# Gather relay moved from single groups to pairs of groups: in-order counts, ring releases and the plan constants that feed them

A Trainium2 kernel in raw Bass, reviewed for correctness before it was run.

## The reference

~~~python
import numpy as np
import jax
import jax.numpy as jnp
def _softmax(x, axis=-1):
    return jax.nn.softmax(x, axis=axis)
def _gelu(x):
    return jax.nn.gelu(x, approximate=True)
def _silu(x):
    return jax.nn.silu(x)
def _sigmoid(x):
    return jax.nn.sigmoid(x)
def _layernorm(x, axis=-1, eps=1e-05):
    m = jnp.mean(x, axis=axis, keepdims=True)
    v = jnp.var(x, axis=axis, keepdims=True)
    return (x - m) / jnp.sqrt(v + eps)
def _scatter_add(tgt, idx, src, axis=0):
    return tgt.at[idx].add(src)
def _segment_sum(src, seg, n):
    return jax.ops.segment_sum(src, seg, n)
kernel_name = 'mk_gnn_preln_d2_gnn_r16_5e939a'
def setup_inputs(seed: int=0):
    np.random.seed(seed)
    _w = jnp.asarray
    def _rec_inputs():
        import jax
        import jax.numpy as jnp
        _gk = jax.random.key(seed)
        x = -0.0003713 + 1 * jax.random.normal(jax.random.fold_in(_gk, 1), (6250, 256), jnp.float32)
        _s = jax.random.randint(jax.random.fold_in(_gk, 2), (50000,), 0, 6250, jnp.int32)
        _d = jax.random.randint(jax.random.fold_in(_gk, 3), (50000,), 0, 6250, jnp.int32)
        _loop = jnp.arange(6250, dtype=jnp.int32)
        src = jnp.concatenate([_s, _d, _loop])
        dst = jnp.concatenate([_d, _s, _loop])
        _o = jnp.argsort(dst, stable=True)
        src = src[_o]
        dst = dst[_o]
        edge_type_8 = jax.random.randint(jax.random.fold_in(_gk, 13), (106250,), 0, 8, jnp.int32)
        return (x, src, dst, edge_type_8)
    x, src, dst, edge_type_8 = _rec_inputs()
    def _L0_gnn_setup():
        import jax, jax.numpy as jnp
        import numpy as np
        N, E, D, R, L = (3125, 15625, 256, 8, 3)
        key = jax.random.key(seed)
        k = jax.random.split(key, 7)
        scale = 1.0 / np.sqrt(D)
        x = jax.random.normal(k[0], (N, D), dtype=jnp.float32)
        edge_index = jax.random.randint(k[1], (2, E), 0, N, dtype=jnp.int64)
        edge_type = jax.random.randint(k[2], (E,), 0, R, dtype=jnp.int64)
        W_rel = jax.random.normal(k[3], (L, R, D, D), dtype=jnp.float32) * scale
        W_root = jax.random.normal(k[4], (L, D, D), dtype=jnp.float32) * scale
        bias = jax.random.normal(k[5], (L, D), dtype=jnp.float32) * 0.02
        return {'x': x, 'edge_index': edge_index, 'edge_type': edge_type, 'W_rel': W_rel, 'W_root': W_root, 'bias': bias}
    _L0_gnn_all = _L0_gnn_setup()
    _L0_gnn_in = {k: v for k, v in _L0_gnn_all.items() if k in ('W_rel', 'W_root', 'bias')}
    del _L0_gnn_all
    def _L1_gnn_setup():
        import jax, jax.numpy as jnp
        import numpy as np
        N_NODES = 6250
        N_EDGES = 200000
        IN_F = 256
        OUT_F = 256
        NEG_SLOPE = 0.2
        key = jax.random.key(seed)
        ks = jax.random.split(key, 8)
        x = jax.random.normal(ks[0], (N_NODES, IN_F), dtype=jnp.float32)
        Wv = jax.random.normal(ks[1], (IN_F, OUT_F), dtype=jnp.float32) / np.sqrt(IN_F)
        bv = jnp.zeros((OUT_F,), dtype=jnp.float32)
        wq = jax.random.normal(ks[2], (OUT_F,), dtype=jnp.float32) / np.sqrt(OUT_F)
        bq = jnp.zeros((), dtype=jnp.float32)
        wk = jax.random.normal(ks[3], (OUT_F,), dtype=jnp.float32) / np.sqrt(OUT_F)
        bk = jnp.zeros((), dtype=jnp.float32)
        src = jax.random.randint(ks[4], (N_EDGES,), 0, N_NODES, dtype=jnp.int32)
        dst = jax.random.randint(ks[5], (N_EDGES,), 0, N_NODES, dtype=jnp.int32)
        return {'x': x, 'Wv': Wv, 'bv': bv, 'wq': wq, 'bq': bq, 'wk': wk, 'bk': bk, 'src': src, 'dst': dst}
    _L1_gnn_all = _L1_gnn_setup()
    _L1_gnn_in = {k: v for k, v in _L1_gnn_all.items() if k in ('Wv', 'bv', 'wq', 'bq', 'wk', 'bk')}
    del _L1_gnn_all
    return {'x': x, 'src': src, 'dst': dst, 'edge_type_8': edge_type_8, 'L0_gnn_W_rel': _L0_gnn_in['W_rel'], 'L0_gnn_W_root': _L0_gnn_in['W_root'], 'L0_gnn_bias': _L0_gnn_in['bias'], 'L1_gnn_Wv': _L1_gnn_in['Wv'], 'L1_gnn_bv': _L1_gnn_in['bv'], 'L1_gnn_wq': _L1_gnn_in['wq'], 'L1_gnn_bq': _L1_gnn_in['bq'], 'L1_gnn_wk': _L1_gnn_in['wk'], 'L1_gnn_bk': _L1_gnn_in['bk']}
def reference(x, src, dst, edge_type_8, L0_gnn_W_rel, L0_gnn_W_root, L0_gnn_bias, L1_gnn_Wv, L1_gnn_bv, L1_gnn_wq, L1_gnn_bq, L1_gnn_wk, L1_gnn_bk):
    import jax
    import jax.numpy as jnp
    def _L0_gnn_ref(x, edge_index, edge_type, W_rel, W_root, bias):
        import jax, jax.numpy as jnp
        import numpy as np
        N, E, D, R, L = (3125, 15625, 256, 8, 3)
        src, dst = (edge_index[0], edge_index[1])
        n_layers = W_rel.shape[0]
        for l in range(n_layers):
            xr = jnp.einsum('nd,rde->rne', x, W_rel[l])
            msg = xr[edge_type, src]
            agg = jax.ops.segment_sum(msg, dst, num_segments=x.shape[0])
            x = jax.nn.relu(agg + x @ W_root[l] + bias[l])
        return x
    def _L1_gnn_ref(x, Wv, bv, wq, bq, wk, bk, src, dst):
        import jax, jax.numpy as jnp
        import numpy as np
        N_NODES = 6250
        N_EDGES = 200000
        IN_F = 256
        OUT_F = 256
        NEG_SLOPE = 0.2
        n = x.shape[0]
        h = x @ Wv + bv
        q = h @ wq + bq
        k = h @ wk + bk
        e = q[src] + k[dst]
        c = jnp.where(e > 0, e, NEG_SLOPE * e)
        m = jax.ops.segment_max(c, dst, num_segments=n)
        ex = jnp.exp(c - m[dst])
        s = jax.ops.segment_sum(ex, dst, num_segments=n)
        attn = ex / s[dst]
        msg = h[src] * attn[:, None]
        out = jax.ops.segment_sum(msg, dst, num_segments=n)
        return out
    edge_index = jnp.stack([src, dst])
    h = jnp.maximum(_layernorm(x, axis=-1), 0.0)
    x = x + _L0_gnn_ref(h, edge_index, edge_type_8, L0_gnn_W_rel, L0_gnn_W_root, L0_gnn_bias)
    h = jnp.maximum(_layernorm(x, axis=-1), 0.0)
    x = x + _L1_gnn_ref(h, L1_gnn_Wv, L1_gnn_bv, L1_gnn_wq, L1_gnn_bq, L1_gnn_wk, L1_gnn_bk, src, dst)
    return x
_drawn_inputs = setup_inputs
def setup_inputs(seed=0):
    import zlib
    import numpy as np
    out = dict(_drawn_inputs(seed))
    spreads = {'L1_gnn_bv': (0.0, 0.8)}
    factors = {'L0_gnn_bias': 8.0, 'L1_gnn_Wv': 4.965, 'L1_gnn_wq': 8.0, 'L1_gnn_wk': 8.0}
    for name, (base, spread) in spreads.items():
        noise = np.random.default_rng([zlib.crc32(name.encode()), seed]).standard_normal(out[name].shape)
        drawn = base * np.exp(spread * noise) if base else spread * noise
        out[name] = jnp.asarray(drawn.astype(out[name].dtype))
    for name, factor in factors.items():
        out[name] = (out[name] * factor).astype(out[name].dtype)
    return out
~~~

## The kernel before

This version passed the check below.

Parts that the change does not touch are left out, as marked.

~~~python
import numpy as np
import concourse.bass as bass
from concourse import mybir
from contextlib import ExitStack
F32 = mybir.dt.float32
I32 = mybir.dt.int32
ALU = mybir.AluOpType
ACT = mybir.ActivationFunctionType
AX = mybir.AxisListType
P = 128
EPS = 1e-5
SLOPE = 0.2
FAR = 1e30
LEAST_MAX = -1e29
def gnn_program(nc, x, src, dst, etype, w_rel, w_root, bias, wv, bv, wq, bq, wk, bk, out):
    N, D = x.shape
    E = src.shape[0]
    L, R = w_rel.shape[0], w_rel.shape[1]
    K = D // P
    NT = (N + P - 1) // P
    LAST = N - (NT - 1) * P
    PAIRS = NT // 2
    assert NT % 2 == 1 and D == K * P and R % 2 == 0
    USES = [PAIRS + 1, PAIRS]
    TROWS = NT * P * R
    HROW = D + 4
    TW = R * D
    RUN = -(-E // (16 * P)) * 16
    RUNS, RUN_TAIL = E // RUN, E % RUN
    LOOPS = -(-(N // P + 5) // 8) * 8
    KEPT = -(-(RUN - N // P + 5) // 8) * 8
    COUNT_BITS, PLACE_BITS, CODE_BITS = LOOPS.bit_length(), 8, 16
    PLACE_AT, CODE_AT = COUNT_BITS, COUNT_BITS + PLACE_BITS
    assert 0 < RUNS < P and LOOPS <= RUN and KEPT <= RUN and TROWS <= 1 << CODE_BITS and CODE_AT + CODE_BITS < 31
    NCH = KEPT
    KM = -(-NCH // P)
    COLS = KM * P
    FIRST_BLOCKS = (KM + 1) // 2
    GROUP = 4
    CH = -(-NCH // (2 * GROUP)) * 2 * GROUP
    GROUPS = CH // GROUP
    RINGS = 10
    RING = GROUP * RINGS
    MEAN = -(-(E - N) * P // N)
    SLOTS = -(-(MEAN + P) // P) + 1
    HELD = SLOTS + 1
    PIECES = -(-HELD // GROUP)
    LAG = 8
    AT_ONCE = 7
    RELEASES = GROUPS - RINGS
    HALF = GROUPS // 2
    STEP = min(SLOTS, (CH - SLOTS) // NT)
    FARB = -(-RUN // HELD)
    FAR_EDGES = FARB * HELD * P
    FAR_PAD = FAR_EDGES // P - RUN
    PLAN = -(-(SLOTS + PIECES) // 8) * 8
    BATCH = 16
    PARTED = 1
    assert SLOTS <= CH and HELD + 2 * GROUP <= RING and HALF <= P and NCH == CH <= COLS and 0 < FAR_PAD
    assert PIECES == -(-SLOTS // GROUP)
    assert (SLOTS + GROUP - 2) // GROUP + 1 <= LAG < RINGS and PIECES >= 3
    assert 1 < KM and FIRST_BLOCKS * P <= 512
    PAD_DST = 1e6
    RINGS_PAST = CH // RING
    def slots_of(c, end=HELD):
        return range(GROUP * c, min(GROUP * (c + 1), end))
    def gathered(c):
        return slots_of(c, SLOTS)
    def uses(g):
        return -(-(GROUPS - g) // RINGS)
    tables = [nc.dram_tensor(f"table{l}", (TROWS, D), F32, kind="Internal").ap() for l in range(L)]
    tables_by_node = [t.rearrange("(n r) d -> n (r d)", r=R) for t in tables]
    h_table = nc.dram_tensor("h_table", (NT * P, HROW), F32, kind="Internal").ap()
    features = nc.dram_tensor("features", (NT * P, K * P), F32, kind="Internal").ap()
    need_dram = nc.dram_tensor("need_dram", (GROUPS,), I32, kind="Internal").ap()
    kept_code = nc.dram_tensor("kept_code", (P * KEPT,), F32, kind="Internal").ap()
    kept_dst = nc.dram_tensor("kept_dst", (P * KEPT,), F32, kind="Internal").ap()
    far_lists = [nc.dram_tensor(f"far_{name}_list", (FAR_EDGES,), I32, kind="Internal").ap() for name in ("code", "src", "dst")]
    ctx = ExitStack()
    with ctx:
        def sb(name, shape, dt=F32):
            return ctx.enter_context(nc.sbuf_tensor(name, shape, dt))
        def sem(name):
            return ctx.enter_context(nc.semaphore(name))
        def sems(name, n):
            return [sem(f"{name}{k}") for k in range(n)]
        WIDTH = HELD * P
# ... lines 88 to 100 left out
        loop_node, loop_base, loop_kind = (sb(name, [P, LOOPS]) for name in ("loop_node", "loop_base", "loop_kind"))
        node_masks = sb("node_masks", [P, 2, GROUP, P])
        tile_kinds = sb("tile_kinds", [P, 2, GROUP, NT])
        sound = sb("sound", [P, 1])
        z = sb("z", [P, 2, D])
# ... lines 106 to 186 left out
        CREDIT = 1
        CONSTS = 10
        sum_ps = [ctx.enter_context(nc.psum_tensor(f"sum_ps{b}", [P, 512], F32)) for b in range(2)]
        turn_ps = ctx.enter_context(nc.psum_tensor("turn_ps", [P, K, P], F32))
        NB = R // 2 + 1
        bank = [ctx.enter_context(nc.psum_tensor(f"bank{q}", [P, 512], F32)) for q in range(NB)]
# ... lines 193 to 275 left out
        EDGE_LOADS = 8
        FAR_STORES = 6
        CHUNK_LOADS = 2 * (bool(KEPT // P) + bool(KEPT % P))
# ... lines 279 to 284 left out
        def bank_of_table(l, q):
            return tables_by_node[l][(NT - 1) * P:NT * P, 512 * q:512 * (q + 1)]
        def table_stored(l, b, uses):
            return 16 * (CREDIT + uses + (l * (R // 2 - 1) if b == (NT - 1) % 2 else 0))
        AT_MOST_GROUPS = (1 << GROUPS.bit_length()) - 1
        AT_MOST_PIECES = (1 << (NT * PIECES).bit_length()) - 1
# ... lines 291 to 314 left out
        SOME = min(9, NT // 2 | 1)
        LATER = (NT - SOME) // 2
        FIRST_CLOSING = 4 if PAIRS >= 20 else 1
        FIRST_STEP = 27 if PAIRS >= 20 else 2 * PAIRS
# ... lines 319 to 322 left out
        def before_layers_at(tile, steps):
# ... lines 324 to 326 left out
            for j in range(PAIRS + 1):
                if j < PAIRS and not at_tile(2 * j) and not at_tile(2 * j + 1):
                    continue
                if j > first:
# ... lines 331 to 340 left out
        def _(pool):
            pool.iota(node_row[:, :], [[1, P]], base=0, channel_multiplier=0,
                      allow_small_or_imprecise_dtypes=True).then_inc(consts_ready, 1)
            pool.iota(tile_base[:, :], [[P, NT + 1]], base=0, channel_multiplier=0,
                      allow_small_or_imprecise_dtypes=True).then_inc(consts_ready, 1)
            pool.iota(node_number[:, :], [[1, 1]], base=0, channel_multiplier=1,
                      allow_small_or_imprecise_dtypes=True).then_inc(consts_ready, 1)
            pool.memset(ident[:, :], 0.0).then_inc(prep_step, 1)
# ... lines 349 to 353 left out
            pool.wait_ge(prep_step, 1)
            pool.affine_select(out=ident[:, :], in_=ident[:, :], compare_op=ALU.not_equal, fill=1.0, base=0,
                               pattern=[[-1, P]], channel_multiplier=1).then_inc(consts_ready, 1)
            pool.memset(far_max[:, :], LEAST_MAX).then_inc(consts_ready, 1)
            pool.memset(far_sum[:, :], 1e-30).then_inc(consts_ready, 1)
# ... lines 359 to 366 left out
            step(pool.memset(pad_zero, 0))
            step(pool.memset(pad_dst, int(PAD_DST)))
            step(pool.memset(code_n, 0.0))
            step(pool.memset(dst_n, PAD_DST))
            step(pool.iota(chunk_id, [[P, KM]], base=0, channel_multiplier=1, allow_small_or_imprecise_dtypes=True))
            step(pool.tensor_scalar(last_node, tile_base[:, 0:NT], float(P - 1), None, ALU.add))
            step(pool.iota(away, [[STEP, NT]], base=0, channel_multiplier=0, allow_small_or_imprecise_dtypes=True))
            step(pool.memset(plan[:, :], 0))
            step(pool.iota(ring_starts, [[RING, RINGS_PAST]], base=RING, channel_multiplier=0,
                           allow_small_or_imprecise_dtypes=True))
            step(pool.iota(slot_number, [[1, SLOTS]], base=0, channel_multiplier=0,
                           allow_small_or_imprecise_dtypes=True))
            step(pool.iota(piece_end, [[GROUP, PIECES]], base=2 * GROUP - 1, channel_multiplier=0,
                           allow_small_or_imprecise_dtypes=True))
            step(pool.memset(piece_end[:, PIECES - 1:PIECES], float(SLOTS - 1 + GROUP)))
            step(pool.iota(limit, [[GROUP, 2]], base=GROUP - 1, channel_multiplier=2 * GROUP,
                           allow_small_or_imprecise_dtypes=True))
            step(pool.iota(five, [[PIECES, NT]], base=0, channel_multiplier=0, allow_small_or_imprecise_dtypes=True))
            pool.wait_ge(weights_loaded, weights_of(0))
            pool.wait_ge(x_some, 16)
            for to, of, first in ((dst_i, dst, 0), (next_i, dst, 1), (src_i, src, 0), (type_i, etype, 0)):
                rest = E - first - RUNS * RUN
                pool.dma_start(to[0:RUNS, :], of[first:first + RUNS * RUN].rearrange("(p e) -> p e", e=RUN)
                               ).then_inc(edges_loaded, 16)
                pool.dma_start(to[RUNS:RUNS + 1, 0:rest], of[first + RUNS * RUN:E].unsqueeze(0)).then_inc(edges_loaded, 16)
            pool.wait_ge(edges_loaded, 16 * EDGE_LOADS)
            for k, (whole, pad) in enumerate(((None, pad_zero), (src_i, pad_zero), (dst_i, pad_dst))):
                pool.dma_start(far_lists[k][RUN * P:FAR_EDGES].rearrange("(p e) -> p e", p=P), pad).then_inc(far_kept, 16)
                if k:
                    pool.dma_start(far_lists[k][0:RUN * P].rearrange("(p e) -> p e", e=RUN), whole).then_inc(far_kept, 16)
            step(pool.tensor_scalar(code_i, src_i, float(R), None, ALU.mult))
            pool.tensor_tensor(code_i, code_i, type_i, ALU.add).then_inc(coded, 1)
            pool.wait_ge(coded, 1)
# ... lines 400 to 426 left out
            step(pool.tensor_copy(empty_chunks, first_f[:, 0:1]))
            step(pool.tensor_scalar(first_f, first_f, empty_chunks[:, 0:1], float(CH - SLOTS), ALU.subtract, ALU.min))
            step(pool.tensor_tensor(other, per_chunk(chunk_id), per_tile(first_f), ALU.subtract))
            step(pool.tensor_scalar(outside, other, 0.0, None, ALU.is_lt))
            step(pool.tensor_scalar(other, other, float(SLOTS - 1), None, ALU.is_gt))
            step(pool.tensor_tensor(outside, outside, other, ALU.add))
            pool.tensor_tensor(meets, meets, outside, ALU.mult).then_inc(broken_marked, 1)
# ... lines 434 to 440 left out
            step(pool.tensor_copy(starts[:, :], first_f[0:1, :]))
            step(pool.tensor_scalar(extra_blocks[:, :], broken[0:1, :], float(FARB), None, ALU.mult))
            at_start = first_f[0:1, :]
            step(pool.tensor_tensor(passed, at_start.unsqueeze(2).to_broadcast([1, NT, RINGS_PAST]),
# ... lines 445 to 447 left out
            step(pool.tensor_tensor(piece_ends, at_start.unsqueeze(2).to_broadcast(by_piece),
                                    piece_end.unsqueeze(1).to_broadcast(by_piece), ALU.add))
            pool.tensor_copy(piece_ends_i, piece_ends).then_inc(plan_marked, 1)
            step(pool.tensor_tensor(past, limit.unsqueeze(2).to_broadcast(full_n),
                                    first_f[0:HALF, :].unsqueeze(1).to_broadcast(full_n), ALU.subtract))
# ... lines 453 to 455 left out
            for k in range(1, PIECES):
                step(pool.tensor_scalar(need_part, past, float(GROUP * k), None, ALU.is_ge))
                if k < PIECES - 1:
                    step(pool.tensor_tensor(need_sum, need_sum, need_part, ALU.add))
# ... lines 460 to 478 left out
            rounded = wraps.rearrange("p (t s) -> p t s", s=SLOTS)
            step(pool.tensor_scalar(rounds, rounds, -float(RING), None, ALU.mult))
            step(pool.tensor_tensor(rounds, rounds, at_start, ALU.add))
            step(pool.tensor_tensor(offsets, rounds.unsqueeze(2).to_broadcast(by_slot),
                                    slot_number.unsqueeze(1).to_broadcast(by_slot), ALU.add))
            step(pool.tensor_scalar(rounded, offsets, float(RING), -float(RING), ALU.is_ge, ALU.mult))
            step(pool.tensor_tensor(offsets, offsets, rounded, ALU.add))
            step(pool.tensor_scalar(plan_rows[:, :, 0:SLOTS], offsets, float(HROW), None, ALU.mult))
            pool.wait_ge(need_reduced, 1)
            step(pool.tensor_copy(need_i, need_f))
            pool.dma_start(need_dram.rearrange("(r j) -> r j", j=2), need_i).then_inc(need_kept, 16)
            pool.wait_ge(need_kept, 16)
            pool.dma_start(need[0:1, :], need_dram.unsqueeze(0)).then_inc(need_loaded, 16)
            pool.wait_ge(need_loaded, 16)
            pool.wait_ge(code_ready, 2)
            pool.wait_ge(far_kept, 16 * FAR_STORES)
            pool.memset(credit[:, 95:96], 0.0).then_inc(plan_ready, 1)
            load_extra_blocks(pool)
            def gather_pass(l, table, width):
                if l:
                    pool.wait_ge(in_order, l * GROUPS)
                for n in range(GROUPS):
                    if n >= RINGS:
                        pool.wait_ge(released, l * RELEASES + n - RINGS + 1)
                    for c in range(GROUP * n, GROUP * (n + 1)):
                        pool.indirect_dma_start(
                            slot(c % RING, width), None, table,
                            bass.IndirectOffsetOnAxis(ap=code[:, c:c + 1], axis=0)).then_inc(landed[n % RINGS], 16)
            def wait_tables(l):
                for b in range(2):
                    pool.wait_ge(stored[b], table_stored(l + 1, b, USES[b] * (l + 1)))
            def far_gather(k, number, listed, landed_here, indices, table, width):
                settle(pool, number + 1)
                pool.wait_ge(listed, number + 1)
                for to, of in ((far_index, indices), (far_dst, far_lists[2])):
                    pool.dma_start(to[:, :], of[bass.ds(k * (HELD * P), HELD * P)].rearrange("(s p) -> p s", p=P),
# ... lines 515 to 544 left out
        def _(sp):
            def load_first_weights(q):
                for k in range(K):
                    sp.dma_start(weights[:, k, 512 * q:512 * (q + 1)].rearrange("p (r e) -> p r e", e=D),
                                 w_rel[0, 512 // D * q:512 // D * (q + 1), k * P:(k + 1) * P, :].rearrange("r p e -> p r e")
                                 ).then_inc(first_weights[q], 16)
            def load_root_weights(l):
                for k in range(K):
                    to = weights[:, k, R * D:(R + 1) * D] if l else first_root[:, k, :]
                    sp.dma_start(to, w_root[l, k * P:(k + 1) * P, :]).then_inc(weights_loaded, 16)
                sp.dma_start(bias_row[:, :], bias[l:l + 1, :].to_broadcast([P, D])).then_inc(weights_loaded, 16)
            def load_weights(l):
                for k in range(K):
                    sp.dma_start(weights[:, k, 0:R * D].rearrange("p (r e) -> p r e", r=R),
                                 w_rel[l, :, k * P:(k + 1) * P, :].rearrange("r p e -> p r e")
                                 ).then_inc(weights_loaded, 16)
                load_root_weights(l)
            def store_table(i, use, b):
                for q in range(R // 2):
                    sp.wait_ge(evacuated[q], CREDIT + i + 1)
                sp.dma_start(tables_by_node[0][bass.ds(i * P, P), :], stage[:, b, :]).then_inc(stored[b], 16)
            def load_start(first, end, arrives):
                sp.dma_start(root[:, first:end, :], x[first * P:end * P, :].rearrange("(n p) d -> p n d", p=P)
                             ).then_inc(arrives, 16)
            def load_later(i, j, b, last=False):
                rows = LAST if last else P
                base = (NT - 1) * P if last else i * P
                sp.wait_ge(x_later[b], 16 * CREDIT + 16 * j)
                sp.dma_start(root[0:rows, i, :], x[bass.ds(base, rows), :]).then_inc(x_later[b], 16)
            load_start(0, 1, x_first)
            for q in range(2):
# ... lines 576 to 579 left out
            load_root_weights(0)
            sp.wait_ge(consts_ready, CONSTS)
            for row, of in ((bv_row, bv), (wq_row, wq), (wk_row, wk)):
                sp.dma_start(row[:, :], of.unsqueeze(0).to_broadcast([P, D])).then_inc(params_loaded, 16)
            for k, of in enumerate((bq, bk)):
                sp.dma_start(bqk[:, k:k + 1], of.unsqueeze(0).to_broadcast([P, 1])).then_inc(params_loaded, 16)
            def store_features(i, j, b):
                sp.wait_ge(xT_ready[b], j + 1)
                sp.dma_start(features[bass.ds(i * P, P), :], xT[:, b, :, :].rearrange("p k n -> p (k n)")
                             ).then_inc(features_stored[b], 16)
            def before_layers(i, j, b):
# ... lines 591 to 600 left out
                before_layers(2 * j, j, 0)
                before_layers(2 * j + 1, j, 1)
            store_features(NT - 1, PAIRS, 0)
            for q in range(R // 2):
                sp.wait_ge(evacuated[q], CREDIT + NT)
                sp.dma_start(bank_of_table(0, q), stage[:, 0, 512 * q:512 * (q + 1)]).then_inc(stored[0], 16)
            for b in range(2):
                sp.wait_ge(features_stored[b], 16 * CREDIT + 16 * USES[b])
            sp.wait_ge(plan_ready, 1)
            sp.wait_ge(need_loaded, 16)
            def relay(l):
                counts = []
                for n in range(GROUPS):
                    sp.wait_ge(landed[n % RINGS], 16 * GROUP * (l * uses(n % RINGS) + n // RINGS + 1))
                    sp.sem_inc(in_order, 1)
                    m = n - LAG
                    if 0 <= m < RELEASES:
                        if m % BATCH == 0:
                            end = min(m + BATCH, GROUPS)
                            _, counts = nc.values_load_multi_w_load_instructions(
                                need[0:1, m:end], engines=[sp.engine], min_val=1, max_val=NT * PIECES,
                                skip_runtime_bounds_check_because="counts of pieces, largest over the tiles")
                        value = (counts[m % BATCH] & AT_MOST_PIECES) + (CREDIT + l * NT * PIECES)
                        settle(sp, value)
                        sp.wait_ge(added, value)
                        sp.sem_inc(released, 1)
            for l in range(L):
                for q in range(NB):
                    sp.wait_ge(evacuated[q], CREDIT + NT * (l + 1))
                for b in range(2):
                    sp.wait_ge(stored[b], table_stored(l + 1, b, USES[b] * (l + 1)))
                if l < L - 1:
                    load_weights(l + 1)
                else:
                    for k in range(K):
                        sp.dma_start(wv_sb[:, k, :], wv[k * P:(k + 1) * P, :]).then_inc(params_loaded, 16)
                relay(l)
            relay(L)
            for b in range(2):
                sp.wait_ge(out_stored[b], 16 * CREDIT + 16 * USES[b])
        @block.vector
        def _(dve):
# ... lines 643 to 649 left out
            for k, counted_by_dma in enumerate(by_dma, len(by_one)):
                nc.vector.memset(credit[:, k:k + 1], 0.0).then_inc(counted_by_dma, 16 * CREDIT)
            assert len(by_one) + len(by_dma) < 92
            dve.wait_ge(consts_ready, CONSTS)
            def statistics(of, t):
# ... lines 655 to 765 left out
            def read_codes():
                dve.wait_ge(far_kept, 16 * FAR_STORES)
                in_order_step(nc.vector.tensor_scalar(moved[:, 0:KEPT], words[:, 0:KEPT], CODE_AT, (1 << CODE_BITS) - 1,
                                                      ALU.logical_shift_right, ALU.bitwise_and))
                nc.vector.tensor_scalar(run_code, moved[:, 0:KEPT], float(TROWS - 1), None, ALU.min).then_inc(closed, 1)
            def read_places():
                in_order_step(nc.vector.tensor_scalar(words[:, 0:KEPT], words[:, 0:KEPT], PLACE_AT, (1 << PLACE_BITS) - 1,
# ... lines 773 to 782 left out
            def read_loops():
                in_order_step(nc.vector.tensor_scalar(loop_index[:, :], loop_code[:, :], -1.0, None, ALU.add))
                in_order_step(nc.vector.tensor_scalar(loop_part[:, :], loop_index[:, :], R.bit_length() - 1, P - 1,
                                                      ALU.arith_shift_right, ALU.bitwise_and))
                in_order_step(nc.vector.tensor_copy(loop_node[:, :], loop_part[:, :]))
                in_order_step(nc.vector.tensor_scalar(loop_part[:, :], loop_index[:, :], R.bit_length() - 1, -P,
                                                      ALU.arith_shift_right, ALU.bitwise_and))
                in_order_step(nc.vector.tensor_copy(loop_base[:, :], loop_part[:, :]))
# ... lines 791 to 803 left out
                nc.vector.tensor_reduce(count, other, AX.X, ALU.add).then_inc(counted, 1)
            def keep_code():
                dve.wait_ge(code_turned, 1)
                first = FIRST_BLOCKS * P
                nc.vector.tensor_copy(code[:, 0:first], sum_ps[0][:, 0:first]).then_inc(code_ready, 1)
                nc.vector.tensor_copy(code[:, first:COLS], sum_ps[1][:, 0:COLS - first]).then_inc(code_ready, 1)
            def any_broken():
                dve.wait_ge(broken_marked, 1)
                in_order_step(nc.vector.tensor_reduce(broken_p, meets.rearrange("p t m -> p (t m)"), AX.X, ALU.max))
                nc.vector.tensor_tensor(broken_p, broken_p, bad, ALU.max).then_inc(broken_reduced, 1)
            def plan_sums():
                dve.wait_ge(plan_marked, 3)
                nc.vector.tensor_scalar(plan_rows[:, :, SLOTS:SLOTS + PIECES], piece_ends_i, GROUP.bit_length() - 1, None,
                                        ALU.arith_shift_right).then_inc(plan_reduced, 1)
                nc.vector.tensor_reduce(rounds, passed, AX.X, ALU.add).then_inc(plan_reduced, 1)
                nc.vector.tensor_reduce(need_f, need_sum, AX.X, ALU.max).then_inc(need_reduced, 1)
            dve.wait_ge(x_first, 16)
            first_norm(0, 0, 0)
            dve.wait_ge(weights_loaded, weights_of(0))
            dve.wait_ge(x_some, 16)
            closings = (find_loops, count_loops, make_words, measure_runs, join_words, list_loop_codes,
                        *(lambda bit=bit, step=step: step(bit) for bit in range(COUNT_BITS)
                          for step in (find_movers, move_up)), read_codes, read_places)
            takings = tuple(lambda k=k: take_loops(k) for k in range(LOOPS // 8))
            before_layers_at(tile_before_layers, (
# ... lines 829 to 833 left out
            for k in range(LOOPS):
                g, at_pair = divmod(k, GROUP)
                if at_pair == 0 and g >= 2:
                    dve.wait_ge(loops_added, g - 1)
                nc.vector.tensor_scalar(node_masks[:, g % 2, at_pair, :], node_row[:, :], loop_node[:, k:k + 1], None,
                                        ALU.is_equal).then_inc(node_masks_ready, 1)
                nc.vector.tensor_scalar(tile_kinds[:, g % 2, at_pair, :], tile_base[:, 0:NT], loop_base[:, k:k + 1],
                                        loop_kind[:, k:k + 1], ALU.is_equal, ALU.mult).then_inc(node_masks_ready, 1)
            dve.wait_ge(loops_added, LOOPS // GROUP)
            in_order_step(nc.vector.tensor_scalar(loop_type[:, :], bank[NB - 1][:, 0:NT], sound[:, 0:1], None, ALU.mult))
            for t in range(R):
                nc.vector.tensor_scalar(loops[:, :, t], loop_type[:, :], float(t + 1), None, ALU.is_equal
                                        ).then_inc(loops_known, 1)
            nc.vector.tensor_scalar(local[:, 0:NT, SLOTS], loop_type[:, :], 0.0, PAD_DST, ALU.is_equal, ALU.mult
# ... lines 848 to 878 left out
            def sum_up(l, i, j, b, loops_first=True):
                if l == 0 and loops_first:
                    add_first_loops(i, j, b)
                settle(dve, pieces_done(l, i))
# ... lines 883 to 906 left out
            def sum_and_normalise(i, j, b, last=False):
                settle(dve, pieces_done(L - 1, i))
                dve.wait_ge(added, pieces_done(L - 1, i))
                nc.vector.tensor_tensor(summed[:, :], sum_ps[b][:, 0:D], root[:, i, :], ALU.add
                                        ).then_inc(summed_ready, 1)
                dve.wait_ge(summed_ready, i + 1)
                dve.wait_ge(x_loaded[b], 16 * (j + 1))
                nc.vector.scalar_tensor_tensor(root[:, i, :], summed[:, :], 0.0, x_tile[:, b, :], ALU.max, ALU.add
                                               ).then_inc(residual_ready, 1)
                settle(dve, i + 1)
                dve.wait_ge(residual_ready, i + 1)
                statistics(root[:, i, :], NT + i)
                normalise(root[:, i, :], L * USES[b] + j, b)
                if last:
                    dve.wait_ge(in_order, L * GROUPS)
                    nc.vector.tensor_scalar(code[:, :], code[:, :], R.bit_length() - 1, None, ALU.arith_shift_right
                                            ).then_inc(code_shifted, 1)
            def to_attention(i, j, b):
                dve.wait_ge(h_ready[b], CREDIT + j + 1)
                dve.wait_ge(h_stored[b], 16 * CREDIT + 16 * j)
                nc.vector.tensor_tensor(h_row[:, b, 0:D], bank[b][:, 0:D], bv_row[:, :], ALU.add
                                        ).then_inc(h_biased[b], 1)
                dve.wait_ge(h_biased[b], CREDIT + j + 1)
                for k, row in enumerate((wq_row, wk_row)):
                    nc.vector.scalar_tensor_tensor(product[:, :], h_row[:, b, 0:D], 1.0, row[:, :], ALU.mult, ALU.mult,
                                                   accum_out=denom[:, k:k + 1]).then_inc(dot_ready, 1)
                    dve.wait_ge(dot_ready, 2 * i + k + 1)
# ... lines 934 to 994 left out
                dve.wait_ge(f_aggregated, applied + 1)
                nc.vector.scalar_tensor_tensor(root[:, i, :], sum_ps[0][:, 0:D], denom[:, 2:3], root[:, i, :],
                                               ALU.mult, ALU.add).then_inc(f_done, 1)
                settle(dve, CREDIT + number + 1)
                dve.wait_ge(f_done, CREDIT + number + 1)
            for b in range(2):
                dve.wait_ge(turned[b], CREDIT + (L + 1) * USES[b])
            with dve.If(nb > 0):
                dve.wait_ge(code_shifted, 1)
                attention_phases(dve, far_attention_block)
            def lower_piece(where, j, b, c):
                slots, groups = where
                settle(dve, L * GROUPS + groups[c])
                dve.wait_ge(others_ready[b], PIECES * j + c + 1)
                dve.wait_ge(in_order, L * GROUPS + groups[c])
                if c == PIECES - 1:
                    dve.wait_ge(own_loaded[b], 16 * (j + 1))
                for s in slots_of(c):
                    source = ring[:, bass.ds(slots[s] + D, 1)] if s < SLOTS else own_rows[:, b, D:D + 1]
                    last = nc.vector.tensor_scalar(masks[:, b, s, :], masks[:, b, s, :], -FAR, source, ALU.mult, ALU.add)
                last.then_inc(masked[b], 1)
            def leaky_piece(i, b, c):
                settle(dve, PIECES * i + c + 1)
                dve.wait_ge(scaled, PIECES * i + c + 1)
                leaky(i, b, c).then_inc(scored[c], 1)
            def max_piece(i, b, c):
                settle(dve, CREDIT + i + 1)
# ... lines 1022 to 1053 left out
            MIDDLE = PIECES - 1
# ... lines 1055 to 1072 left out
        def _(act):
# ... lines 1074 to 1143 left out
            def load_x(i, b, last=False):
                rows = LAST if last else P
                base = (NT - 1) * P if last else i * P
                act.dma_start(x_tile[0:rows, b, :], x[bass.ds(base, rows), :]).then_inc(x_loaded[b], 16)
            def build_mask(l, i, j, b, last=False):
                if l or not isinstance(i, int) or i > 1:
# ... lines 1150 to 1257 left out
            def store_out(i, j, b, last=False):
                act.wait_ge(out_ready[b], CREDIT + j + 1)
                rows = LAST if last else P
                base = (NT - 1) * P if last else i * P
                act.dma_start(out[bass.ds(base, rows), :], z[0:rows, b, :]).then_inc(out_stored[b], 16)
            def load_own(i, b):
                act.dma_start(own_rows[:, b, :], h_table[bass.ds(i * P, P), :]).then_inc(own_loaded[b], 16)
            LATE = PIECES - 2
# ... lines 1266 to 1307 left out
        def _(pe):
# ... lines 1309 to 1314 left out
            def transform(step, use, b, banks, first=False, lead=False, between=None):
# ... lines 1316 to 1318 left out
                for q in banks:
# ... lines 1320 to 1325 left out
                    for k in range(K):
                        last = nc.tensor.matmul(bank[q][:, 0:width], xT[:, b, k, :],
                                                weights[:, k, 512 * q:512 * q + width],
                                                start=(k == 0), stop=(k == K - 1))
                    last.then_inc(transformed[b], 2 if first and q == NB - 2 else 1)
                    if q == 0 and between:
                        found = between()
                return found
            AHEAD = list(range(NB - 2))
            REST = list(range(NB - 2, NB))
            FIRST_REST = REST[:-1]
# ... lines 1337 to 1363 left out
            transform(NT - 1, PAIRS, 0, AHEAD + FIRST_REST, first=True)
            for g in range(LOOPS // GROUP):
                pe.wait_ge(node_masks_ready, 2 * GROUP * (g + 1))
                for k in range(GROUP):
                    last = nc.tensor.matmul(bank[NB - 1][:, 0:NT], node_masks[:, g % 2, k, :], tile_kinds[:, g % 2, k, :],
                                            start=(g == k == 0), stop=(g == LOOPS // GROUP - 1 and k == GROUP - 1))
                last.then_inc(loops_added, 1)
            load_extra_blocks(pe)
# ... lines 1372 to 1383 left out
                    further(pe, lambda k, i: far_conv_block((l * nb + k) * NT + i))
            def at_offset(offset):
                return ring[:, bass.ds(offset, D)]
            def sum_tile(l, where, j, b, pieces=range(PIECES)):
                slots, groups = where
                use = l * USES[b] + j
                if l == 0 and pieces[0] == 0:
                    pe.wait_ge(features_loaded[b], 16 * (use + 1))
                    for k in range(K):
                        nc.tensor.matmul(sum_ps[b][:, 0:D], first_T[:, b, k, :], first_root[:, k, :],
                                         start=(k == 0), stop=False)
                for c in pieces:
                    settle(pe, l * GROUPS + groups[c])
                    pe.wait_ge(mask_ready[b], PIECES * use + c + 1)
                    pe.wait_ge(in_order, l * GROUPS + groups[c])
                    for s in gathered(c):
                        last = nc.tensor.matmul(sum_ps[b][:, 0:D], masks[:, b, s, :], at_offset(slots[s]),
                                                start=(s == 0 and l > 0), stop=(s == SLOTS - 1))
                    last.then_inc(added, 1)
            def turn_sum(l, j, b):
                turn((l + 1) * USES[b] + j, b)
            def next_table(l, i, j, b, upcoming=None):
                if l == 0 and i < NT - 1:
                    settle(pe, loops_done(i + 1, R))
                    pe.wait_ge(back_step, loops_done(i + 1, R))
                return transform((l + 1) * NT + i, (l + 1) * USES[b] + j, b, AHEAD + REST,
                                 between=None if upcoming is None else lambda: load_plan(pe, upcoming))
# ... lines 1411 to 1450 left out
            def turn_scores(b, c):
                for s in slots_of(c):
                    last = nc.tensor.transpose(score_ps[c % 2][:, s % GROUP * P:(s % GROUP + 1) * P], masks[:, b, s, :],
                                               ident[:, :])
                return last
            def turn_back(b, c):
                for s in slots_of(c):
                    last = nc.tensor.transpose(attn_ps[c % 2][:, s % GROUP * P:(s % GROUP + 1) * P],
                                               scores[b][:, s * P:(s + 1) * P], ident[:, :])
                return last
# ... lines 1461 to 1489 left out
            LATEST = [max(c for c in range(PIECES) if c % 2 == parity) for parity in range(2)]
# ... lines 1491 to 1519 left out
_INS = ['x', 'src', 'dst', 'edge_type_8', 'L0_gnn_W_rel', 'L0_gnn_W_root', 'L0_gnn_bias', 'L1_gnn_Wv', 'L1_gnn_bv',
        'L1_gnn_wq', 'L1_gnn_bq', 'L1_gnn_wk', 'L1_gnn_bk']
def kernel(**inputs):
# ... lines 1523 to 1526 left out
    for name in _INS:
        a = np.ascontiguousarray(inputs[name])
        arrays[f"in_{name}_dram"] = a
        args.append(nc.dram_tensor(f"in_{name}_dram", a.shape, mybir.dt.from_np(a.dtype), kind="ExternalInput").ap())
    args.append(nc.dram_tensor("out_0_dram", inputs['x'].shape, F32, kind="ExternalOutput").ap())
# ... lines 1532 to 1535 left out
~~~

## The change

The sync engine relays landed gathers to the consumers in order and returns ring space to the gathering engine. This version does both once per two groups of four chunks instead of once per group, which halves the relay's semaphore traffic and its register-valued waits. The per-piece thresholds in the plan, the pass offsets, the lag and the release indices are restated in units of eight chunks. The ring itself, the gathers and the arithmetic stay as they were.

~~~diff
--- before.py
+++ after.py
@@ -44,11 +44,14 @@
     MEAN = -(-(E - N) * P // N)
     SLOTS = -(-(MEAN + P) // P) + 1
     HELD = SLOTS + 1
     PIECES = -(-HELD // GROUP)
-    LAG = 8
+    RELAYED = 2
+    RELAY = RELAYED * GROUP
+    RELAYS = GROUPS // RELAYED
+    LAG = 3
     AT_ONCE = 7
-    RELEASES = GROUPS - RINGS
+    RELEASES = (GROUPS - RINGS) // RELAYED
     HALF = GROUPS // 2
     STEP = min(SLOTS, (CH - SLOTS) // NT)
     FARB = -(-RUN // HELD)
     FAR_EDGES = FARB * HELD * P
@@ -57,9 +60,9 @@
     BATCH = 16
     PARTED = 1
     assert SLOTS <= CH and HELD + 2 * GROUP <= RING and HALF <= P and NCH == CH <= COLS and 0 < FAR_PAD
     assert PIECES == -(-SLOTS // GROUP)
-    assert (SLOTS + GROUP - 2) // GROUP + 1 <= LAG < RINGS and PIECES >= 3
+    assert GROUPS % RELAYED == RINGS % RELAYED == 0 and (SLOTS + GROUP - 1 + RELAY - 1) // RELAY <= LAG < RINGS // RELAYED and PIECES >= 3
     assert 1 < KM and FIRST_BLOCKS * P <= 512
     PAD_DST = 1e6
     RINGS_PAST = CH // RING
     def slots_of(c, end=HELD):
@@ -375,11 +378,11 @@
             step(pool.iota(ring_starts, [[RING, RINGS_PAST]], base=RING, channel_multiplier=0,
                            allow_small_or_imprecise_dtypes=True))
             step(pool.iota(slot_number, [[1, SLOTS]], base=0, channel_multiplier=0,
                            allow_small_or_imprecise_dtypes=True))
-            step(pool.iota(piece_end, [[GROUP, PIECES]], base=2 * GROUP - 1, channel_multiplier=0,
+            step(pool.iota(piece_end, [[GROUP, PIECES]], base=GROUP - 1 + RELAY, channel_multiplier=0,
                            allow_small_or_imprecise_dtypes=True))
-            step(pool.memset(piece_end[:, PIECES - 1:PIECES], float(SLOTS - 1 + GROUP)))
+            step(pool.memset(piece_end[:, PIECES - 1:PIECES], float(SLOTS - 1 + RELAY)))
             step(pool.iota(limit, [[GROUP, 2]], base=GROUP - 1, channel_multiplier=2 * GROUP,
                            allow_small_or_imprecise_dtypes=True))
             step(pool.iota(five, [[PIECES, NT]], base=0, channel_multiplier=0, allow_small_or_imprecise_dtypes=True))
             pool.wait_ge(weights_loaded, weights_of(0))
@@ -495,12 +498,12 @@
             pool.memset(credit[:, 95:96], 0.0).then_inc(plan_ready, 1)
             load_extra_blocks(pool)
             def gather_pass(l, table, width):
                 if l:
-                    pool.wait_ge(in_order, l * GROUPS)
+                    pool.wait_ge(in_order, l * RELAYS)
                 for n in range(GROUPS):
-                    if n >= RINGS:
-                        pool.wait_ge(released, l * RELEASES + n - RINGS + 1)
+                    if n >= RINGS and n % RELAYED == 0:
+                        pool.wait_ge(released, l * RELEASES + (n - RINGS) // RELAYED + 1)
                     for c in range(GROUP * n, GROUP * (n + 1)):
                         pool.indirect_dma_start(
                             slot(c % RING, width), None, table,
                             bass.IndirectOffsetOnAxis(ap=code[:, c:c + 1], axis=0)).then_inc(landed[n % RINGS], 16)
@@ -609,19 +612,20 @@
             sp.wait_ge(plan_ready, 1)
             sp.wait_ge(need_loaded, 16)
             def relay(l):
                 counts = []
-                for n in range(GROUPS):
-                    sp.wait_ge(landed[n % RINGS], 16 * GROUP * (l * uses(n % RINGS) + n // RINGS + 1))
+                for k in range(RELAYS):
+                    for n in range(RELAYED * k, RELAYED * (k + 1)):
+                        sp.wait_ge(landed[n % RINGS], 16 * GROUP * (l * uses(n % RINGS) + n // RINGS + 1))
                     sp.sem_inc(in_order, 1)
-                    m = n - LAG
-                    if 0 <= m < RELEASES:
+                    m = RELAYED * (k - LAG)
+                    if 0 <= m < RELAYED * RELEASES:
                         if m % BATCH == 0:
                             end = min(m + BATCH, GROUPS)
                             _, counts = nc.values_load_multi_w_load_instructions(
                                 need[0:1, m:end], engines=[sp.engine], min_val=1, max_val=NT * PIECES,
                                 skip_runtime_bounds_check_because="counts of pieces, largest over the tiles")
-                        value = (counts[m % BATCH] & AT_MOST_PIECES) + (CREDIT + l * NT * PIECES)
+                        value = (counts[m % BATCH + RELAYED - 1] & AT_MOST_PIECES) + (CREDIT + l * NT * PIECES)
                         settle(sp, value)
                         sp.wait_ge(added, value)
                         sp.sem_inc(released, 1)
             for l in range(L):
@@ -812,9 +816,9 @@
                 in_order_step(nc.vector.tensor_reduce(broken_p, meets.rearrange("p t m -> p (t m)"), AX.X, ALU.max))
                 nc.vector.tensor_tensor(broken_p, broken_p, bad, ALU.max).then_inc(broken_reduced, 1)
             def plan_sums():
                 dve.wait_ge(plan_marked, 3)
-                nc.vector.tensor_scalar(plan_rows[:, :, SLOTS:SLOTS + PIECES], piece_ends_i, GROUP.bit_length() - 1, None,
+                nc.vector.tensor_scalar(plan_rows[:, :, SLOTS:SLOTS + PIECES], piece_ends_i, RELAY.bit_length() - 1, None,
                                         ALU.arith_shift_right).then_inc(plan_reduced, 1)
                 nc.vector.tensor_reduce(rounds, passed, AX.X, ALU.add).then_inc(plan_reduced, 1)
                 nc.vector.tensor_reduce(need_f, need_sum, AX.X, ALU.max).then_inc(need_reduced, 1)
             dve.wait_ge(x_first, 16)
@@ -917,9 +921,9 @@
                 dve.wait_ge(residual_ready, i + 1)
                 statistics(root[:, i, :], NT + i)
                 normalise(root[:, i, :], L * USES[b] + j, b)
                 if last:
-                    dve.wait_ge(in_order, L * GROUPS)
+                    dve.wait_ge(in_order, L * RELAYS)
                     nc.vector.tensor_scalar(code[:, :], code[:, :], R.bit_length() - 1, None, ALU.arith_shift_right
                                             ).then_inc(code_shifted, 1)
             def to_attention(i, j, b):
                 dve.wait_ge(h_ready[b], CREDIT + j + 1)
@@ -1003,11 +1007,11 @@
                 dve.wait_ge(code_shifted, 1)
                 attention_phases(dve, far_attention_block)
             def lower_piece(where, j, b, c):
                 slots, groups = where
-                settle(dve, L * GROUPS + groups[c])
+                settle(dve, L * RELAYS + groups[c])
                 dve.wait_ge(others_ready[b], PIECES * j + c + 1)
-                dve.wait_ge(in_order, L * GROUPS + groups[c])
+                dve.wait_ge(in_order, L * RELAYS + groups[c])
                 if c == PIECES - 1:
                     dve.wait_ge(own_loaded[b], 16 * (j + 1))
                 for s in slots_of(c):
                     source = ring[:, bass.ds(slots[s] + D, 1)] if s < SLOTS else own_rows[:, b, D:D + 1]
@@ -1392,11 +1396,11 @@
                     for k in range(K):
                         nc.tensor.matmul(sum_ps[b][:, 0:D], first_T[:, b, k, :], first_root[:, k, :],
                                          start=(k == 0), stop=False)
                 for c in pieces:
-                    settle(pe, l * GROUPS + groups[c])
+                    settle(pe, l * RELAYS + groups[c])
                     pe.wait_ge(mask_ready[b], PIECES * use + c + 1)
-                    pe.wait_ge(in_order, l * GROUPS + groups[c])
+                    pe.wait_ge(in_order, l * RELAYS + groups[c])
                     for s in gathered(c):
                         last = nc.tensor.matmul(sum_ps[b][:, 0:D], masks[:, b, s, :], at_offset(slots[s]),
                                                 start=(s == 0 and l > 0), stop=(s == SLOTS - 1))
                     last.then_inc(added, 1)
~~~

## The check

The check is the build for the chip, then a run in the instruction-level simulator with its race detector on. The run must end, and the outputs must be finite and agree with the reference within bounds. The ways it can end:

A. it passes
B. a data race: two accesses to the same memory (SBUF, PSUM or DRAM) that nothing orders, a PSUM bank conflict among them
C. a semaphore race: a wait that different increments can meet, or an increment or clear that is not ordered with a wait and can change what the wait sees
D. deadlock or hang: instructions wait on each other for ever, whether the build finds the cycle, the simulator stops, or the run times out
E. NaN or inf turns up in an output or on the way
F. wrong values: finite, but they differ from the reference by more than the check allows
G. a read of memory that was never written or still holds another tile's data, or an access out of bounds
H. the build refuses the kernel: no space, an operand or instruction that the hardware rules do not allow, or a check of the builder such as low-precision accumulation
I. the chip stops the program with an error

## The review, before the run

Numbers first. N=6250 gives NT=49, and E=106250 gives RUN=832, KEPT=NCH=CH=792 and GROUPS=198. SLOTS=18, HELD=19, PIECES=5, RINGS=10 and RING=40. The new constants are RELAY=8, RELAYS=99, LAG=3 and RELEASES=94. The asserts hold: 198 and 10 are even, and (18+3+7)//8 = 3 <= 3 < 5.

**Consumer thresholds.** Piece c ends at chunk first+4c+3, in relay (first+4c+3)>>3, so it needs (first+4c+11)>>3 increments. `base=GROUP - 1 + RELAY` is 11. The last piece uses 18-1+8 = 25, and `RELAY.bit_length() - 1` is 3. The largest first is 774, and (774+25)>>3 = 99 = RELAYS, so no wait exceeds the pass total. The mask AT_MOST_GROUPS is 255, wide enough.

**Pass offsets.** Each pass gives 99 `in_order` increments. The visible waits in `gather_pass`, the code shift, `lower_piece` and `sum_tile` all moved to RELAYS.

**Release counts.** m = 2(k-3) runs over 0..186 for k = 3..96, which is 94 increments per pass. The pool waits at even n from 10 to 196 for (n-10)//2+1 = 1..94. An odd n is covered by its even partner. RINGS is even, so pair n, n+1 lands exactly on the slots of pair n-10, n-9.

**Ring reuse (race).** Releasing a pair needs the later group's count. `counts[m % BATCH + RELAYED - 1]` is need[m+1]. The count is a maximum over tiles of pieces whose start is at or before the group's last chunk, so it cannot fall with g and covers group m too. The index is at most 15. The last batch loads need[176:192] and uses up to index 11. PE reads are ordered before overwrite by `added`, then `released`, then the pool's wait.

**Semaphore race on `landed`.** Group n+10 can increment landed[n%10] only after its release. That release follows the relay's wait for group n by three steps. At a pass boundary the pool waits for `l * RELAYS`. Both landed waits precede the single `sem_inc(in_order, 1)`, so consumers are ordered after both groups.

**Deadlock inside a tile.** At step k, chunks through 8k+7 are announced. The relay then waits for pieces that start at or before 8(k-3)+7 = 8k-17. Such a count may require a whole earlier tile whose first is at most 8k-17, so its last chunk is at most 8k. That chunk is already announced. On the supply side, pair k needs k-4 releases, and steps through k-1 have made at least that many.

**Least trusted place.** It is the lag in the attention pass. The old guaranteed distance from a required piece start to the landed edge was 32 chunks (LAG 8 groups). It is now 24 (LAG 3 pairs). `lower_piece` runs on DVE ahead of the sums and waits for `in_order`.

Consecutive tiles start about 16 to 17 chunks apart. Lowering the next tile's piece 0 ahead of the current tile's sum needs at most f+20, and piece 1 needs f+24; both fit. Lowering piece 2 first would need f+27 or f+28. That could stall when the current tile starts in the upper half of a relay.

The loop bodies that decide this order are not shown. The assert keeps the same SLOTS+GROUP-1 = 21 chunk requirement, which covers a tile plus one further piece even at a gap of 18. Nothing visible shows a deeper dependency. In the conv pass, sums are issued in tile order on PE, so `added` advances as chunks land.

**Other checks.** No shape, dtype, PSUM bank or matmul flag changes. The plan constants are small integers, exact in float. `need` keeps its 198 entries. The first table load occurs at m=0, before any use of `counts`. The numerics and the order of summation are unchanged. A stale GROUPS-based wait in omitted code would hang, but none is visible.

Chances: A 0.76, B 0.04, C 0.02, D 0.14, E 0.005, F 0.015, G 0.01, H 0.005, I 0.005.

Forecast: A.

## The result

The version passed the check. It also gave the right result on a Trainium2 chip.

## Which parts matter

Each of these was run through the same check:

- the change without its part at lines 61 to 381 (from `assert (SLOTS + GROUP - 2) // GROUP + 1 <= LAG < RINGS and PIECES >= 3`) of the kernel before: was refused by the build ("AssertionError:  /   line 1536, in kernel: gnn_program(nc, *args) /   line 64, in gnn_program: assert (SLOTS + GROUP - 2) // GROUP + 1 <= LAG < RINGS and PIECES >= 3")
- the change without its part at lines 499 to 617 (from `pool.wait_ge(in_order, l * GROUPS)`) of the kernel before: was refused by the build ("IndexError: tuple index out of range /   line 1535, in kernel: gnn_program(nc, *args) /   line 547, in gnn_program: @block.sync")
- the change without its part at lines 1007 to 1398 (from `settle(dve, L * GROUPS + groups[c])`) of the kernel before: deadlocked ("DeadlockException: Deadlock detected! / simulate(): machine quiescent with 5 timeline(s) still parked — deadlock: /   core 0 I-12962: parked on SemWait { wait: SyncWait { sync_type: semaphore, id: 185, ant_name: Some("added"), wait_mode: sem_ge_reg, wait_value: None, wait_reg: Some("SP_tmp_12958") }, receive_overhead_ns: 0 }")

## Why

With this input GROUPS is 198, RINGS 10, SLOTS 18 and PIECES 5. RELAY is 8 chunks, RELAYS 99, RELEASES 94 and LAG 3.

**The two visible consumers, `sum_tile` and `lower_piece`, wait until their chunks are announced.** Piece c of a tile starting at chunk f ends at f+4c+3, in relay (f+4c+3)>>3, so it needs (f+4c+11)>>3 increments. That is `base=GROUP - 1 + RELAY` with `RELAY.bit_length() - 1`. The last piece uses `SLOTS - 1 + RELAY`, which is 25. The old base 7 under the new shift would break it. At f=5, piece 0 ends at chunk 8, in the second relay, but (5+7)>>3 is 1 (not run).

**Announcement follows both landings.** The inner loop waits `landed[n % RINGS]` for both groups before the one `sp.sem_inc(in_order, 1)`. Group n+10 can raise the same semaphore only after the release of group n's pair, which the relay gives three steps later.

**A slot is refilled only after the sums that read it.** `counts[m % BATCH + RELAYED - 1]` is need[m+1]. It counts pieces that start at or before the last chunk of the pair, so it covers every sum that reads either group; the DVE reads in `lower_piece` are not themselves counted. Plain `counts[m % BATCH]` would leave out pieces starting in the second group (not run). BATCH is even, so a pair never straddles a load. The pool's even n from 10 to 196 ask for 1 to 94 releases, and each pass gives 94.

**The relay does not starve itself in the sums.** At step k it has made k+1 increments of the pass before it waits for `added`. The last counted piece starts at or before 8k-17. A whole earlier tile then has f at most 8k-17, and its last piece needs at most (8k-17+25)>>3 = k+1 increments. The bound is met exactly. On the supply side, pair k needs k-4 releases, and the steps through k-1 make at least that many.

**Pass offsets.** The run with the parts from `settle(dve, L * GROUPS + groups[c])` left out deadlocked, with SP parked on `added`. The old and new texts agree at l=0. At l=1, PE's `pe.wait_ge(in_order, l * GROUPS + groups[c])` asks for at least 199, while two whole passes give 198.

In SP's order, `sem_inc(in_order, 1)` precedes the wait for `added`, and later increments follow that wait. In PE's order, the wait for `in_order` precedes the matmuls and `last.then_inc(added, 1)`. So at l=1 SP waits for PE, and PE waits for increments that SP would make only past its own wait. PE's place is inferred, since the message names only SP's.

**The other two runs stopped at build.** Without the assert's part, the old expression gives 20//4+1 = 6, which is not at most 3. Without the `gather_pass` and relay-loop part, m again steps by one. At m=15 the kept index 16 is past the sixteen loaded values, which fits the IndexError. Neither run tests plan constants or release arithmetic at run time.

**Not settled.** The loops that interleave `lower_piece` with the sums in the attention pass are left out. The guaranteed distance there fell from 32 chunks to 24. The pass shows that 24 suffices for this input, not how much is needed. No other LAG for the pair relay and no other graph was run.

## On a chip

A simulator pass shows one timing of the gathers, and the order in which real DMA engines finish is left to the chip. The Trainium skill's "DMA: Bandwidth & Descriptors" page says only the full increment means the data has landed; the relay waits for the full 64 of each group, and the pair release, or at a pass boundary the pool's wait for `l * RELAYS`, keeps the next use of that semaphore behind it. The stated run on a Trainium2 chip gave the right result, which covers that run only.

## The review in hindsight

The forecast was right. Two steps decided it. One was converting every count to real numbers: 99 increments per pass, 94 releases, thresholds up to (774+25)>>3 = 99. The other was the lag argument ending in "so its last chunk is at most 8k. That chunk is already announced."

The remark that a stale GROUPS-based wait would hang matches the deadlock seen when the consumer offsets were left out.

One real gap is in the ring-reuse step: "PE reads are ordered before overwrite by `added`". `lower_piece` also reads the ring on DVE, through `ring[:, bass.ds(slots[s] + D, 1)]`. That reader was weighed only for deadlock and not traced against the overwrite. Its link to the later sum runs through lines left out, and the change leaves the order of release after `added` as it was.

The doubt over the attention-pass lag was placed well, with 24 against 32 chunks worked out. It could not be closed from the visible lines.

## What to carry to other kernels

When the unit of a progress counter is coarsened, convert every user of that counter together: thresholds with their rounding, per-pass offsets, release indices and the lag. Leaving the consumers' offsets in the old unit deadlocked here, and leaving the producer loop in the old unit failed at build. When several slots are released at once, check that the awaited count covers the readers of each of them, on every engine that reads; here the last group's count does so for the sums. Then check with numbers that every counted reader needs only what has been announced before that wait.
